# Four-layer graph attention network with label aggregation and gated update

A Trainium2 kernel in raw Bass, and a series of changes to it. Each change is traced through the code, then its result is given.

The kernel runs 16 rounds, each over two units of two graphs, and every engine but the sync engine walks the same `ORDER` list of steps inside its own `Fori` loop. The sync engine loads inputs and stores `xnat`; the tensor engine does projections, scores and transposes into four PSUM banks per unit. The scalar engine evacuates PSUM and evaluates `Exp` and `Tanh`, the vector engine does masking, row maxima, layer norm and hi/lo splits, and the pool engine scales attention rows and applies gamma and beta. Nearly every buffer exists once per unit. Order between engines comes only from semaphores that are never reset: `Signal.at(it, k)` gives the cumulative count of the k-th increment in round `it`, and `Own` does the same within the vector and pool streams.

## The inputs

The reference program's inputs, by name, type and shape:

~~~text
x: float32 [64, 128, 256]
adj: int32 [64, 128, 128]
L0_gnn_Wq: float32 [256, 256]
L0_gnn_bq: float32 [256]
L0_gnn_Wk: float32 [256, 256]
L0_gnn_bk: float32 [256]
L0_gnn_Wv: float32 [256, 256]
L0_gnn_bv: float32 [256]
L0_gnn_gamma: float32 [256]
L0_gnn_beta: float32 [256]
L1_gnn_Wq: float32 [256, 256]
L1_gnn_Wk: float32 [256, 256]
L1_gnn_Wv: float32 [256, 256]
L1_gnn_Wo: float32 [256, 256]
L1_gnn_bo: float32 [256]
L1_gnn_gamma: float32 [256]
L1_gnn_beta: float32 [256]
L2_gnn_Wq: float32 [256, 256]
L2_gnn_bq: float32 [256]
L2_gnn_Wk: float32 [256, 256]
L2_gnn_bk: float32 [256]
L2_gnn_Wv: float32 [256, 256]
L2_gnn_bv: float32 [256]
L2_gnn_Wo: float32 [256, 256]
L2_gnn_bo: float32 [256]
L2_gnn_gamma: float32 [256]
L2_gnn_beta: float32 [256]
L3_gnn_Wd: float32 [256, 1024]
L3_gnn_bd: float32 [256]
L3_gnn_Wri: float32 [256, 256]
L3_gnn_bri: float32 [256]
L3_gnn_Wrh: float32 [256, 256]
L3_gnn_brh: float32 [256]
L3_gnn_Wzi: float32 [256, 256]
L3_gnn_bzi: float32 [256]
L3_gnn_Wzh: float32 [256, 256]
L3_gnn_bzh: float32 [256]
L3_gnn_Wni: float32 [256, 256]
L3_gnn_bni: float32 [256]
L3_gnn_Wnh: float32 [256, 256]
L3_gnn_bnh: float32 [256]
L3_gnn_gamma: float32 [256]
L3_gnn_beta: float32 [256]
~~~

## The kernel

This version passes the check below.

~~~python
from contextlib import ExitStack
import numpy as np
import concourse.bass as bass
from concourse import mybir
P = 128
GRAPHS = 64
D = 256
NC = D // P
HEADS = 8
HD = D // HEADS
HC = P // HD
LABELS = 4
G = 2
UNITS = 2
ROUNDS = GRAPHS // (G * UNITS)
GN = G * P
LN_EPS = 1e-5
DEG_EPS = 1e-8
ALPHA = 0.1
HOPS = 4
ALU = mybir.AluOpType
ACT = mybir.ActivationFunctionType
AX_X = mybir.AxisListType.X
F32 = mybir.dt.float32
F32R = mybir.dt.float32r
I32 = mybir.dt.int32
SLOTS = ["q0", "k0", "v0", "q2", "k2", "v2", "d0", "d1", "d2", "d3",
         "ri", "zi", "ni", "rh", "zh", "nh"]
LOADED = len(SLOTS)
SLOT = {n: i for i, n in enumerate(SLOTS + ["g1", "vo1"])}
COLS = ["bq0", "bk0", "bv0", "bq2", "bk2", "bv2", "bd", "bri", "brh", "bzi", "bzh", "bni", "bnh",
        "gamma0", "beta0", "gamma1", "beta1", "gamma2", "beta2"]
COL = {n: NC * i for i, n in enumerate(COLS)}
ROWS = ["gamma0", "beta0", "gamma1", "beta1", "gamma2", "beta2", "gamma3", "beta3", "bo1", "bo2"]
ROW = {n: i for i, n in enumerate(ROWS)}
class Signal:
    def __init__(self, sems, per_round):
        self.sem, self.per_round = sems, per_round
    def __getitem__(self, u):
        return self.sem[u]
    def at(self, it, k):
        return it * self.per_round + k
class Own:
    def __init__(self, sem, per_round):
        self.sem, self.per_round, self.used = sem, per_round, 0
    def next(self, it):
        self.used += 1
        return it * self.per_round + self.used
DVE_OWN = 190
POOL_OWN = 8
def gnn_program(nc, x, xt, adj, weights, l1_weights, wo2, cols, rows, out):
    ctx = ExitStack()
    with ctx:
        def sb(name, shape, dt=F32):
            return ctx.enter_context(nc.sbuf_tensor(name, shape, dt))
        def sem(name):
            return ctx.enter_context(nc.semaphore(name))
        def per_unit(name, shape, dt=F32):
            return [sb(f"{name}_{u}", shape, dt) for u in range(UNITS)]
        def aliased(name, over, shape, dt):
            return [nc.alloc_sbuf_tensor_at(f"{name}_{u}", shape, dt, offset=nc.lookup_mloc(over[u]).addr) for u in range(UNITS)]
        ident = sb("ident", [P, P])
        w_hi = sb("w_hi", [P, len(SLOT), NC, D], F32R)
        w_lo = sb("w_lo", [P, len(SLOT), NC, D], F32R)
        wo2_sb = sb("wo2_sb", [P, NC, D])
        col = sb("col", [P, NC * len(COLS)])
        half = sb("half", [P, 2 * NC])
        row = sb("row", [P, len(ROWS), D])
        fill = sb("fill", [P, 3])
        magic = sb("magic", [P, G], I32)
        pidle = sb("pidle", [P, 1])
        psink = [sb(f"psink_{u}", [P, 1]) for u in range(2)]
        x_in = per_unit("x_in", [P, G, D])
        xt_in = per_unit("xt_in", [P, NC, G, P])
        adj_in = per_unit("adj_in", [P, G, P], I32)
        absent = per_unit("absent", [P, G, P], I32)
        adj_f = per_unit("adj_f", [P, G, P])
        xT = per_unit("xT", [P, NC, GN])
        xT_hi = per_unit("xT_hi", [P, NC, GN], F32R)
        xT_lo = per_unit("xT_lo", [P, NC, GN], F32R)
        xnat = per_unit("xnat", [P, G, D])
        y = per_unit("y", [P, G, D])
        qT = per_unit("qT", [P, NC, GN])
        kT = per_unit("kT", [P, NC, GN])
        vT = per_unit("vT", [P, NC, GN])
        vnat = per_unit("vnat", [P, G, D])
        kblk = per_unit("kblk", [P, NC, G, HC, P])
        E = per_unit("E", [P, G, NC, HC, P])
        PT = per_unit("PT", [P, G, NC, HC, P])
        wT = per_unit("wT", [P, G, LABELS, P])
        oT_hi = per_unit("oT_hi", [P, NC, GN], F32R)
        oT_lo = per_unit("oT_lo", [P, NC, GN], F32R)
        nmax = per_unit("nmax", [P, G, NC, HC])
        rmax = per_unit("rmax", [P, G, NC, HC])
        esum = per_unit("esum", [P, G, NC, HC])
        rsum = per_unit("rsum", [P, G, NC, HC])
        cnt = per_unit("cnt", [P, G, LABELS])
        rcnt = per_unit("rcnt", [P, G, LABELS])
        stats = per_unit("stats", [P, G, 6])
        mv = per_unit("mv", [P, G, 2])
        var = per_unit("var", [P, G])
        rstd = per_unit("rstd", [P, G])
        seed = per_unit("seed", [P, G], I32)
        nt = per_unit("nt", [P, G])
        zT, rT = kT, kT
        agg_hi = aliased("agg_hi", E, [P, NC, LABELS, G, P], F32R)
        agg_lo = aliased("agg_lo", PT, [P, NC, LABELS, G, P], F32R)
        ps = [[ctx.enter_context(nc.psum_tensor(f"bank_{u}_{b}", [P, 512], F32)) for b in range(4)]
              for u in range(UNITS)]
        def signal(name, per_round):
            return Signal([sem(f"{name}_{u}") for u in range(UNITS)], per_round)
        loaded = signal("loaded", 4 * 16)
        adj_ready = signal("adj_ready", 1)
        x0_hi = signal("x0_hi", 1)
        xt32 = signal("xt32", 3)
        xt_ready = signal("xt_ready", 4)
        proj = signal("proj", 8)
        q_ready = signal("q_ready", 3)
        k_ready = signal("k_ready", 2)
        kblk_ready = signal("kblk_ready", 2)
        v_ready = signal("v_ready", 2)
        vback = signal("vback", 2)
        vn_ready = signal("vn_ready", 3)
        s_ready = signal("s_ready", 9)
        max_ready = signal("max_ready", 9)
        exp_ready = signal("exp_ready", 9)
        r_ready = signal("r_ready", 9)
        e_ready = signal("e_ready", 9)
        p_t = signal("p_t", 9)
        pt_ready = signal("pt_ready", 9)
        o_t = signal("o_t", 10)
        zt_ready = signal("zt_ready", 10)
        back = signal("back", 11)
        z_ready = signal("z_ready", 6)
        nrm_ready = signal("nrm_ready", 4)
        n_t = signal("n_t", 3)
        xn_ready = signal("xn_ready", 4)
        wm_cnt = signal("wm_cnt", 1)
        wm_ready = signal("wm_ready", 1)
        w_t = signal("w_t", 2)
        wt_ready = signal("wt_ready", 2)
        agg = signal("agg", 4)
        agg_hi_ready = signal("agg_hi_ready", 4)
        agg_lo_ready = signal("agg_lo_ready", 4)
        out_t = signal("out_t", 1)
        out32 = signal("out32", 1)
        out_ready = signal("out_ready", 1)
        gates = signal("gates", 3)
        gate_ready = signal("gate_ready", 3)
        r_used = signal("r_used", 1)
        mixed = signal("mixed", 1)
        mixed_t = signal("mixed_t", 1)
        stored = signal("stored", 16)
        w_loaded = [sem(f"w_loaded_{j}") for j in range(LOADED // 4 + 1)]
        c_loaded, w_split, w_read, l1_prod, consts = (
            sem(n) for n in ("c_loaded", "w_split", "w_read", "l1_prod", "consts"))
        wmade = sem("wmade")
        dve_own, pool_own = Own(sem("dve_own"), DVE_OWN), Own(sem("pool_own"), POOL_OWN)
        dve_pre, pool_pre = sem("dve_pre"), sem("pool_pre")
        UR = range(UNITS)
        ORDER = [(step, u) for step in
                 ["in", "qkv0", "soft0", "hop0", "hop1", "hop2", "hop3", "norm1", "l1a", "l1b", "norm2",
                  "qkv2", "soft2", "pv2", "norm3", "agg", "out", "gate", "fin"] for u in UR]
        x_v = x.rearrange("(r u g) n d -> r u n g d", u=UNITS, g=G)
        xt_v = xt.rearrange("(r u g) (c p) n -> r u p c g n", u=UNITS, g=G, p=P)
        adj_v = adj.rearrange("(r u g) n m -> r u n g m", u=UNITS, g=G)
        out_v = out.rearrange("(r u g) n d -> r u n g d", u=UNITS, g=G)
        def rowc(name, n=G):
            return row[:, ROW[name]:ROW[name] + 1, :].to_broadcast([P, n, D])
        def colc(name, c):
            return col[:, COL[name] + c:COL[name] + c + 1]
        def flat(t):
            return t[:].rearrange("p a b -> p (a b)")
        stage = [kblk[j][:].rearrange("p c g h n -> p (c g h n)").rearrange("p (s c d) -> p s c d", s=4, c=NC)
                 for j in UR]
        WR = LOADED // 4
        block = ctx.enter_context(nc.Block())
        @block.sync
        def _(sp):
            sp.dma_start(col[:], cols).then_inc(c_loaded, 16)
            sp.dma_start(row[:], rows.unsqueeze(0).to_broadcast([P, len(ROWS), D])).then_inc(c_loaded, 16)
            sp.dma_start(wo2_sb[:], wo2).then_inc(c_loaded, 16)
            for j in range(WR):
                if j >= 2:
                    sp.wait_ge(w_split, j - 1)
                sp.dma_start(stage[j % 2], weights[:, 4 * j:4 * j + 4]).then_inc(w_loaded[j], 16)
            sp.wait_ge(w_split, WR - 1)
            sp.dma_start(stage[WR % 2], l1_weights).then_inc(w_loaded[WR], 16)
            def load(r, u):
                sp.dma_start(x_in[u][:], x_v[r, u]).then_inc(loaded[u], 16)
                for c in range(NC):
                    sp.dma_start(xt_in[u][:, c], xt_v[r, u][:, c]).then_inc(loaded[u], 16)
                sp.dma_start(adj_in[u][:], adj_v[r, u]).then_inc(loaded[u], 16)
            def store(r, u, it):
                sp.wait_ge(xn_ready[u], xn_ready.at(it, 4))
                sp.dma_start(out_v[r, u], xnat[u][:]).then_inc(stored[u], 16)
            for u in UR:
                load(0, u)
            with sp.Fori(0, ROUNDS - 1) as it:
                for u in UR:
                    sp.wait_ge(adj_ready[u], adj_ready.at(it, 1))
                    sp.wait_ge(nrm_ready[u], nrm_ready.at(it, 1))
                    load(it + 1, u)
                for u in UR:
                    store(it, u, it)
            for u in UR:
                store(ROUNDS - 1, u, ROUNDS - 1)
                sp.wait_ge(stored[u], stored.at(ROUNDS, 16))
        @block.tensor
        def _(pe):
            def split_product(o, w, n, xh, xl, first, last, count=1):
                for kc in range(NC):
                    for j, (a, b) in enumerate(((w_hi, xh), (w_hi, xl), (w_lo, xh))):
                        mm = nc.tensor.matmul(o[0], a[:, n, kc, o[1] * P:(o[1] + 1) * P], b(kc),
                                              start=first and kc == 0 and j == 0,
                                              stop=last and kc == NC - 1 and j == 2)
                return mm
            def project(bank, names, u):
                for oc in range(NC):
                    for i, (n, hi, lo) in enumerate(names):
                        mm = split_product((bank[:, oc * GN:(oc + 1) * GN], oc), None, SLOT[n], hi, lo,
                                           i == 0, i == len(names) - 1)
                return mm
            pe.wait_ge(w_loaded[WR], 16)
            s = stage[WR % 2]
            for b, (i, j) in enumerate(((0, 1), (2, 3))):
                for kc in range(NC):
                    for jc in range(NC):
                        mm = nc.tensor.matmul(ps[0][b][:, kc * D:(kc + 1) * D], s[:, i, jc, kc * P:(kc + 1) * P],
                                              s[:, j, jc, :], start=jc == 0, stop=jc == NC - 1)
                mm.then_inc(l1_prod, 1)
            pe.wait_ge(wmade, 1)
            with pe.Fori(0, ROUNDS) as it:
                def x_parts(u):
                    return (lambda kc: xT_hi[u][:, kc, :], lambda kc: xT_lo[u][:, kc, :])
                for step, u in ORDER:
                    b = ps[u]
                    if step in ("qkv0", "qkv2"):
                        L = int(step[-1])
                        a = 0 if L == 0 else 1
                        pe.wait_ge(xt_ready[u], xt_ready.at(it, L + 1))
                        for i, n in enumerate("qkv"):
                            project(b[i], [(f"{n}{L}", *x_parts(u))], u).then_inc(proj[u], 1)
                        pe.wait_ge(v_ready[u], v_ready.at(it, a + 1))
                        for g in range(G):
                            for c in range(NC):
                                mm = nc.tensor.transpose(b[3][:, (g * NC + c) * P:(g * NC + c + 1) * P],
                                                         vT[u][:, c, g * P:(g + 1) * P], ident[:])
                        mm.then_inc(vback[u], 1)
                        pe.wait_ge(q_ready[u], q_ready.at(it, L + 1))
                        pe.wait_ge(kblk_ready[u], kblk_ready.at(it, a + 1))
                        for g in range(G):
                            for c in range(NC):
                                if (g, c) == (1, 1):
                                    pe.wait_ge(vn_ready[u], vn_ready.at(it, L + 1))
                                nc.tensor.matmul(b[g * NC + c][:, :], qT[u][:, c, g * P:(g + 1) * P],
                                                 kblk[u][:, c, g].rearrange("p h n -> p (h n)"),
                                                 start=True, stop=True).then_inc(s_ready[u], 1)
                    if step in ("soft0", "soft2"):
                        k0 = 0 if step == "soft0" else 5
                        for g in range(G):
                            for c in range(NC):
                                k = g * NC + c
                                pe.wait_ge(e_ready[u], e_ready.at(it, k0 + k + 1))
                                for h in range(HC):
                                    mm = nc.tensor.transpose(b[k][:, h * P:(h + 1) * P], E[u][:, g, c, h], ident[:])
                                mm.then_inc(p_t[u], 1)
                    if step[:3] == "hop" or step == "pv2":
                        t = int(step[3]) if step[0] == "h" else HOPS
                        if t == 0:
                            pe.wait_ge(pt_ready[u], pt_ready.at(it, 4))
                        if t == HOPS:
                            pe.wait_ge(pt_ready[u], pt_ready.at(it, 9))
                        for g in range(G):
                            if 0 < t < HOPS:
                                pe.wait_ge(z_ready[u], z_ready.at(it, G * (t - 1) + g + 1))
                            for h in range(HEADS):
                                c, hh = divmod(h, HC)
                                mm = nc.tensor.matmul(b[g][hh * HD:(hh + 1) * HD, c * P:(c + 1) * P],
                                                      vnat[u][:, g, h * HD:(h + 1) * HD], PT[u][:, g, c, hh],
                                                      start=True, stop=True)
                            mm.then_inc(o_t[u], 1)
                        for g in range(G):
                            pe.wait_ge(zt_ready[u], zt_ready.at(it, G * t + g + 1))
                            for c in range(NC):
                                zc = zT[u][:, c, g * P:(g + 1) * P]
                                if t < HOPS:
                                    mm = nc.tensor.transpose(b[2 + g][:, c * P:(c + 1) * P], zc, ident[:])
                                else:
                                    mm = nc.tensor.matmul(b[2 + g][:, 0:D], zc, wo2_sb[:, c, :],
                                                          start=c == 0, stop=c == NC - 1)
                            mm.then_inc(back[u], 1)
                    if step[:4] == "norm":
                        L = int(step[-1])
                        pe.wait_ge(nrm_ready[u], nrm_ready.at(it, L))
                        for c in range(NC):
                            for g in range(G):
                                mm = nc.tensor.transpose(b[0][:, c * GN + g * P:c * GN + (g + 1) * P],
                                                         y[u][:, g, c * P:(c + 1) * P], ident[:])
                        mm.then_inc(n_t[u], 1)
                    if step == "l1a":
                        pe.wait_ge(xt_ready[u], xt_ready.at(it, 2))
                        project(b[0], [("g1", *x_parts(u))], u).then_inc(proj[u], 1)
                        n = SLOT["vo1"]
                        for g in range(G):
                            for c in range(NC):
                                xs = slice(g * P, (g + 1) * P)
                                for j, (a, w) in enumerate(((xT_hi, w_hi), (xT_lo, w_hi), (xT_hi, w_lo))):
                                    mm = nc.tensor.matmul(b[1][:, g * D:(g + 1) * D], a[u][:, c, xs], w[:, n, c, :],
                                                          start=c == 0 and j == 0, stop=c == NC - 1 and j == 2)
                        mm.then_inc(proj[u], 1)
                        pe.wait_ge(q_ready[u], q_ready.at(it, 2))
                        for g in range(G):
                            for c in range(NC):
                                xs = slice(g * P, (g + 1) * P)
                                mm = nc.tensor.matmul(b[2][:, g * P:(g + 1) * P], qT[u][:, c, xs], xT[u][:, c, xs],
                                                      start=c == 0, stop=c == NC - 1)
                        mm.then_inc(s_ready[u], 1)
                    if step == "l1b":
                        pe.wait_ge(e_ready[u], e_ready.at(it, 5))
                        for g in range(G):
                            mm = nc.tensor.transpose(b[3][:, g * P:(g + 1) * P], E[u][:, g, 0, 0], ident[:])
                        mm.then_inc(p_t[u], 1)
                        pe.wait_ge(pt_ready[u], pt_ready.at(it, 5))
                        pe.wait_ge(vn_ready[u], vn_ready.at(it, 2))
                        for g in range(G):
                            mm = nc.tensor.matmul(b[0][:, g * D:(g + 1) * D], PT[u][:, g, 0, 0], vnat[u][:, g, :],
                                                  start=True, stop=True)
                        mm.then_inc(back[u], 1)
                    if step == "agg":
                        pe.wait_ge(wm_ready[u], wm_ready.at(it, 1))
                        pe.wait_ge(xt_ready[u], xt_ready.at(it, 4))
                        for g in range(G):
                            for d in range(LABELS):
                                mm = nc.tensor.transpose(b[g][:, d * P:(d + 1) * P], E[u][:, g, 0, d], ident[:])
                            mm.then_inc(w_t[u], 1)
                        pe.wait_ge(xn_ready[u], xn_ready.at(it, 3))
                        pe.wait_ge(wt_ready[u], wt_ready.at(it, 2))
                        for g in range(G):
                            for c in range(NC):
                                nc.tensor.matmul(b[g * NC + c][:, :], xnat[u][:, g, c * P:(c + 1) * P],
                                                 wT[u][:, g].rearrange("p d n -> p (d n)"),
                                                 start=True, stop=True).then_inc(agg[u], 1)
                    if step == "out":
                        pe.wait_ge(agg_lo_ready[u], agg_lo_ready.at(it, 4))
                        project(b[0], [(f"d{d}",
                                        (lambda kc, d=d: agg_hi[u][:, kc, d].rearrange("p g n -> p (g n)")),
                                        (lambda kc, d=d: agg_lo[u][:, kc, d].rearrange("p g n -> p (g n)")))
                                       for d in range(LABELS)], u).then_inc(out_t[u], 1)
                        project(b[3], [("nh", *x_parts(u))], u)
                    if step == "gate":
                        o_parts = (lambda kc: oT_hi[u][:, kc, :], lambda kc: oT_lo[u][:, kc, :])
                        pe.wait_ge(out_ready[u], out_ready.at(it, 1))
                        project(b[1], [("rh", *x_parts(u)), ("ri", *o_parts)], u).then_inc(gates[u], 1)
                        project(b[2], [("zh", *x_parts(u)), ("zi", *o_parts)], u).then_inc(gates[u], 1)
                        project(b[0], [("ni", *o_parts)], u).then_inc(gates[u], 1)
                    if step == "fin":
                        pe.wait_ge(mixed[u], mixed.at(it, 1))
                        for g in range(G):
                            for c in range(NC):
                                mm = nc.tensor.transpose(b[1][:, g * D + c * P:g * D + (c + 1) * P],
                                                         qT[u][:, c, g * P:(g + 1) * P], ident[:])
                        mm.then_inc(mixed_t[u], 1)
        @block.scalar
        def _(act):
            for j in range(WR):
                act.wait_ge(w_loaded[j], 16)
                nc.scalar.activation(w_hi[:, 4 * j:4 * j + 4].rearrange("p s c d -> p (s c d)"),
                                     stage[j % 2].rearrange("p s c d -> p (s c d)"), ACT.Copy).then_inc(w_read, 1)
            for b, (n, scale) in enumerate((("g1", float(D) ** -0.5), ("vo1", 1.0))):
                act.wait_ge(l1_prod, b + 1)
                nc.scalar.activation(w_hi[:, SLOT[n]].rearrange("p c d -> p (c d)"), ps[0][b][:, :], ACT.Copy,
                                     scale=scale).then_inc(w_read, 1)
            act.wait_ge(wmade, 1)
            with act.Fori(0, ROUNDS) as it:
                for step, u in ORDER:
                    b = ps[u]
                    if step == "in":
                        act.wait_ge(loaded[u], loaded.at(it, 64))
                        nc.scalar.activation(adj_f[u][:], adj_in[u][:], ACT.Copy)
                        nc.scalar.activation(flat(xT_hi[u]), xt_in[u][:].rearrange("p c g n -> p (c g n)"),
                                             ACT.Copy).then_inc(x0_hi[u], 1)
                    if step in ("qkv0", "qkv2"):
                        L = int(step[-1])
                        p0 = 0 if L == 0 else 5
                        for i, (n, t, ready, k) in enumerate((("q", qT, q_ready, L + 1),
                                                             ("k", kT, k_ready, L // 2 + 1),
                                                             ("v", vT, v_ready, L // 2 + 1))):
                            act.wait_ge(proj[u], proj.at(it, p0 + i + 1))
                            for c in range(NC):
                                a = nc.scalar.activation(t[u][:, c, :], b[i][:, c * GN:(c + 1) * GN], ACT.Identity,
                                                         bias=colc(f"b{n}{L}", c))
                            a.then_inc(ready[u], 1)
                        act.wait_ge(vback[u], vback.at(it, L // 2 + 1))
                        nc.scalar.activation(flat(vnat[u]), b[3][:, :], ACT.Copy).then_inc(vn_ready[u], 1)
                    if step in ("soft0", "soft2"):
                        k0 = 0 if step == "soft0" else 5
                        scale = 1.0 if step == "soft0" else float(HD) ** -0.5
                        for k in range(G * NC):
                            g, c = divmod(k, NC)
                            act.wait_ge(max_ready[u], max_ready.at(it, k0 + k + 1))
                            for h in range(HC):
                                a = nc.scalar.activation(E[u][:, g, c, h], b[k][:, h * P:(h + 1) * P], ACT.Exp,
                                                         bias=nmax[u][:, g, c, h:h + 1], scale=scale,
                                                         accum_out=esum[u][:, g, c, h:h + 1])
                            a.then_inc(exp_ready[u], 1)
                        for k in range(G * NC):
                            g, c = divmod(k, NC)
                            act.wait_ge(p_t[u], p_t.at(it, k0 + k + 1))
                            nc.scalar.activation(PT[u][:, g, c].rearrange("p h n -> p (h n)"), b[k][:, :],
                                                 ACT.Copy).then_inc(pt_ready[u], 1)
                    if step[:3] == "hop" and step != "hop3":
                        t = int(step[3])
                        for g in range(G):
                            act.wait_ge(back[u], back.at(it, G * t + g + 1))
                            nc.scalar.activation(vnat[u][:, g, :], b[2 + g][:, 0:D], ACT.Copy).then_inc(z_ready[u], 1)
                    if step[:4] == "norm":
                        L = int(step[-1])
                        act.wait_ge(n_t[u], n_t.at(it, L))
                        for c in range(NC):
                            a = nc.scalar.activation(xT[u][:, c, :], b[0][:, c * GN:(c + 1) * GN], ACT.Identity,
                                                     bias=colc(f"beta{L - 1}", c), scale=colc(f"gamma{L - 1}", c))
                        a.then_inc(xt32[u], 1)
                    if step == "l1a":
                        act.wait_ge(proj[u], proj.at(it, 4))
                        nc.scalar.activation(flat(qT[u]), b[0][:, :], ACT.Copy).then_inc(q_ready[u], 1)
                        act.wait_ge(proj[u], proj.at(it, 5))
                        nc.scalar.activation(flat(vnat[u]), b[1][:, :], ACT.Copy).then_inc(vn_ready[u], 1)
                    if step == "l1b":
                        act.wait_ge(max_ready[u], max_ready.at(it, 5))
                        for g in range(G):
                            a = nc.scalar.activation(E[u][:, g, 0, 0], b[2][:, g * P:(g + 1) * P], ACT.Exp,
                                                     bias=nmax[u][:, g, 0, 0:1], accum_out=esum[u][:, g, 0, 0:1])
                        a.then_inc(exp_ready[u], 1)
                        act.wait_ge(p_t[u], p_t.at(it, 5))
                        nc.scalar.activation(PT[u][:, :, 0, 0], b[3][:, 0:GN].rearrange("p (g n) -> p g n", g=G),
                                             ACT.Copy).then_inc(pt_ready[u], 1)
                    if step == "agg":
                        for g in range(G):
                            act.wait_ge(w_t[u], w_t.at(it, g + 1))
                            nc.scalar.activation(wT[u][:, g].rearrange("p d n -> p (d n)"), b[g][:, :],
                                                 ACT.Copy).then_inc(wt_ready[u], 1)
                        for k in range(G * NC):
                            g, c = divmod(k, NC)
                            act.wait_ge(agg[u], agg.at(it, k + 1))
                            nc.scalar.activation(agg_hi[u][:, c, :, g, :],
                                                 b[k][:, :].rearrange("p (d n) -> p d n", d=LABELS),
                                                 ACT.Copy).then_inc(agg_hi_ready[u], 1)
                    if step == "out":
                        act.wait_ge(out_t[u], out_t.at(it, 1))
                        for c in range(NC):
                            a = nc.scalar.activation(qT[u][:, c, :], b[0][:, c * GN:(c + 1) * GN], ACT.Relu,
                                                     bias=colc("bd", c))
                        a.then_inc(out32[u], 1)
                    if step == "gate":
                        for i, t in enumerate((rT, vT)):
                            act.wait_ge(gates[u], gates.at(it, i + 1))
                            for c in range(NC):
                                a = nc.scalar.activation(t[u][:, c, :], b[i + 1][:, c * GN:(c + 1) * GN], ACT.Tanh,
                                                         bias=half[:, NC * i + c:NC * i + c + 1], scale=0.5)
                            a.then_inc(gate_ready[u], 1)
                        act.wait_ge(r_used[u], r_used.at(it, 1))
                        for c in range(NC):
                            v = vnat[u][:, c, :]
                            a = nc.scalar.activation(v, v, ACT.Tanh, bias=colc("bni", c))
                        a.then_inc(gate_ready[u], 1)
        @block.gpsimd
        def _(pool):
            own = pool_own
            nc.gpsimd.memset(pidle[:], 0.0)
            nc.gpsimd.memset(ident[:], 0.0).then_inc(pool_pre, 1)
            pool.wait_ge(pool_pre, 1)
            nc.gpsimd.affine_select(out=ident[:], in_=ident[:], compare_op=ALU.not_equal, fill=1.0, base=0,
                                    pattern=[[-1, P]], channel_multiplier=1).then_inc(consts, 1)
            for u in UR:
                pool.sem_inc(stored[u], 16)
            pool.wait_ge(wmade, 1)
            with pool.Fori(0, ROUNDS) as it:
                def scale_shift(u, gamma, beta):
                    nc.gpsimd.tensor_tensor(xnat[u][:], y[u][:], rowc(gamma), ALU.mult).then_inc(own.sem, 1)
                    pool.wait_ge(own.sem, own.next(it))
                    return nc.gpsimd.tensor_tensor(xnat[u][:], xnat[u][:], rowc(beta), ALU.add)
                for step, u in ORDER:
                    if step == "in":
                        pool.wait_ge(loaded[u], loaded.at(it, 64))
                        nc.gpsimd.tensor_tensor(psink[u][:], pidle[:], pidle[:], ALU.mult)
                        nc.gpsimd.tensor_scalar(absent[u][:], adj_in[u][:], 0.0, None, ALU.is_equal)\
                            .then_inc(adj_ready[u], 1)
                    if step in ("soft0", "soft2", "l1b"):
                        k0 = {"soft0": 0, "l1b": 4, "soft2": 5}[step]
                        for k in range(1 if step == "l1b" else G * NC):
                            g, c = divmod(k, NC)
                            pool.wait_ge(r_ready[u], r_ready.at(it, k0 + k + 1))
                            if step == "l1b":
                                e, r = E[u][:, :, 0, 0], rsum[u][:, :, 0, 0:1].to_broadcast([P, G, P])
                            else:
                                e, r = E[u][:, g, c], rsum[u][:, g, c].unsqueeze(2).to_broadcast([P, HC, P])
                            nc.gpsimd.tensor_tensor(e, e, r, ALU.mult).then_inc(e_ready[u], 1)
                    if step[:4] == "norm":
                        L = int(step[-1])
                        pool.wait_ge(nrm_ready[u], nrm_ready.at(it, L))
                        if L == 1:
                            pool.wait_ge(stored[u], stored.at(it, 16))
                        scale_shift(u, f"gamma{L - 1}", f"beta{L - 1}").then_inc(xn_ready[u], 1)
                    if step == "agg":
                        pool.wait_ge(wm_cnt[u], wm_cnt.at(it, 1))
                        for g in range(G):
                            w = E[u][:, g, 0]
                            a = nc.gpsimd.tensor_tensor(w, w, rcnt[u][:, g].unsqueeze(2).to_broadcast([P, LABELS, P]),
                                                        ALU.mult)
                        a.then_inc(wm_ready[u], 1)
                    if step == "fin":
                        pool.wait_ge(nrm_ready[u], nrm_ready.at(it, 4))
                        scale_shift(u, "gamma3", "beta3").then_inc(xn_ready[u], 1)
                used = own.used
            assert used == POOL_OWN, used
        @block.vector
        def _(dve):
            own = dve_own
            pre = [0]
            def settle(ins):
                pre[0] += 1
                ins.then_inc(dve_pre, 1)
                dve.wait_ge(dve_pre, pre[0])
            for L, v in enumerate((-16384.0, -1e30, -3e38)):
                nc.vector.memset(fill[:, L:L + 1], v)
            dve.wait_ge(c_loaded, 48)
            for i, n in enumerate("rz"):
                for c in range(NC):
                    settle(nc.vector.tensor_tensor(half[:, NC * i + c:NC * i + c + 1], colc(f"b{n}i", c),
                                                   colc(f"b{n}h", c), ALU.add))
            settle(nc.vector.tensor_scalar(half[:], half[:], 0.5, None, ALU.mult))
            for j in range(WR):
                dve.wait_ge(w_read, j + 1)
                nc.vector.tensor_tensor(w_lo[:, 4 * j:4 * j + 4].rearrange("p s c d -> p (s c d)"),
                                        stage[j % 2].rearrange("p s c d -> p (s c d)"),
                                        w_hi[:, 4 * j:4 * j + 4].bitcast(F32).rearrange("p s c d -> p (s c d)"),
                                        ALU.subtract).then_inc(w_split, 1)
            for b, (n, scale) in enumerate((("g1", float(D) ** -0.5), ("vo1", 1.0))):
                dve.wait_ge(w_read, WR + b + 1)
                settle(nc.vector.scalar_tensor_tensor(w_lo[:, SLOT[n]].rearrange("p c d -> p (c d)"), ps[0][b][:, :],
                                                      scale, w_hi[:, SLOT[n]].bitcast(F32).rearrange("p c d -> p (c d)"),
                                                      ALU.mult, ALU.subtract))
            dve.wait_ge(consts, 1)
            for u in UR:
                settle(nc.vector.memset(kblk[u][:], 0.0))
            nc.vector.memset(magic[:], 0x5F3759DF).then_inc(wmade, 1)
            with dve.Fori(0, ROUNDS) as it:
                def link(ins):
                    ins.then_inc(own.sem, 1)
                    dve.wait_ge(own.sem, own.next(it))
                def layer_norm(u, src):
                    for g in range(G):
                        a = nc.vector.bn_stats(stats[u][:, g, :], src[g])
                    link(a)
                    nc.vector.memset(var[u][:], 0.0)
                    for g in range(G):
                        a = nc.vector.bn_aggr(mv[u][:, g, :], stats[u][:, g, :])
                    link(a)
                    link(nc.vector.tensor_scalar(var[u][:], mv[u][:, :, 1], LN_EPS, None, ALU.add))
                    link(nc.vector.tensor_scalar(seed[u][:], var[u][:].bitcast(I32), 1, None,
                                                 ALU.arith_shift_right))
                    link(nc.vector.tensor_tensor(rstd[u][:].bitcast(I32), magic[:], seed[u][:], ALU.subtract))
                    for _ in range(3):
                        link(nc.vector.scalar_tensor_tensor(nt[u][:], rstd[u][:], -0.5, rstd[u][:], ALU.mult, ALU.mult))
                        link(nc.vector.tensor_tensor(nt[u][:], nt[u][:], var[u][:], ALU.mult))
                        link(nc.vector.scalar_tensor_tensor(rstd[u][:], nt[u][:], 1.5, rstd[u][:], ALU.add, ALU.mult))
                    for g in range(G):
                        a = nc.vector.tensor_scalar(y[u][:, g, :], src[g], mv[u][:, g, 0:1], rstd[u][:, g:g + 1],
                                                    ALU.subtract, ALU.mult)
                    a.then_inc(nrm_ready[u], 1)
                for step, u in ORDER:
                    b = ps[u]
                    if step == "in":
                        dve.wait_ge(x0_hi[u], x0_hi.at(it, 1))
                        nc.vector.tensor_tensor(flat(xT_lo[u]), xt_in[u][:].rearrange("p c g n -> p (c g n)"),
                                                flat(xT_hi[u]).bitcast(F32), ALU.subtract).then_inc(xt_ready[u], 1)
                    if step in ("qkv0", "qkv2"):
                        a = int(step[-1]) // 2
                        dve.wait_ge(k_ready[u], k_ready.at(it, a + 1))
                        for h in range(HC):
                            q = slice(h * HD, (h + 1) * HD)
                            cp = nc.vector.tensor_copy(kblk[u][q, :, :, h, :],
                                                       kT[u][q].rearrange("p c (g n) -> p c g n", g=G))
                        cp.then_inc(kblk_ready[u], 1)
                    if step in ("soft0", "soft2", "l1b"):
                        k0 = {"soft0": 0, "l1b": 4, "soft2": 5}[step]
                        L = {"soft0": 0, "l1b": 1, "soft2": 2}[step]
                        scale = {"soft0": 1.0, "l1b": 1.0, "soft2": float(HD) ** -0.5}[step]
                        if step == "soft0":
                            dve.wait_ge(adj_ready[u], adj_ready.at(it, 1))
                        ks = range(1 if step == "l1b" else G * NC)
                        def views(k):
                            g, c = divmod(k, NC)
                            if step == "l1b":
                                return (b[2][:, 0:GN].rearrange("p (g n) -> p g n", g=G), absent[u][:],
                                        rmax[u][:, :, 0, 0], nmax[u][:, :, 0, 0], esum[u][:, :, 0, 0],
                                        rsum[u][:, :, 0, 0], G)
                            return (b[k][:, :].rearrange("p (h n) -> p h n", h=HC),
                                    absent[u][:, g:g + 1, :].to_broadcast([P, HC, P]),
                                    rmax[u][:, g, c], nmax[u][:, g, c], esum[u][:, g, c], rsum[u][:, g, c], HC)
                        for k in ks:
                            s, m, mx, nm, _, _, n = views(k)
                            dve.wait_ge(s_ready[u], s_ready.at(it, k0 + k + 1))
                            nc.vector.memset(mx, 0.0)
                            link(nc.vector.copy_predicated(s, m, fill[:, L:L + 1].unsqueeze(2).to_broadcast([P, n, P])))
                            link(nc.vector.tensor_reduce(mx, s, AX_X, ALU.max))
                            nc.vector.tensor_scalar(nm, mx, -2.0 if L == 2 else -1.0, scale / 2 if L == 2 else 1.0,
                                                    ALU.mult, ALU.mult).then_inc(max_ready[u], 1)
                        for k in ks:
                            _, _, _, _, es, rs, _ = views(k)
                            dve.wait_ge(exp_ready[u], exp_ready.at(it, k0 + k + 1))
                            if step == "soft0":
                                link(nc.vector.reciprocal(rs, es))
                                nc.vector.tensor_scalar(rs, rs, 1.0 - ALPHA, None, ALU.mult).then_inc(r_ready[u], 1)
                            else:
                                nc.vector.reciprocal(rs, es).then_inc(r_ready[u], 1)
                    if step[:3] == "hop" or step == "pv2":
                        t = int(step[3]) if step[0] == "h" else HOPS
                        for g in range(G):
                            dve.wait_ge(o_t[u], o_t.at(it, G * t + g + 1))
                            o = b[g][:, 0:D].rearrange("p (c n) -> p c n", c=NC)
                            z = zT[u][:, :, g * P:(g + 1) * P]
                            if t < HOPS:
                                a = nc.vector.scalar_tensor_tensor(z, vT[u][:, :, g * P:(g + 1) * P], ALPHA, o,
                                                                   ALU.mult, ALU.add)
                            else:
                                a = nc.vector.tensor_copy(z, o)
                            a.then_inc(zt_ready[u], 1)
                        if t >= HOPS - 1:
                            if t == HOPS:
                                dve.wait_ge(xn_ready[u], xn_ready.at(it, 2))
                            for g in range(G):
                                dve.wait_ge(back[u], back.at(it, (G * t if t < HOPS else G * t + 1) + g + 1))
                                res = x_in[u] if t < HOPS else xnat[u]
                                a = nc.vector.tensor_tensor(y[u][:, g, :], b[2 + g][:, 0:D], res[:, g, :], ALU.add)
                            link(a)
                            if t == HOPS:
                                link(nc.vector.tensor_tensor(y[u][:], y[u][:], rowc("bo2"), ALU.add))
                    if step == "l1b":
                        dve.wait_ge(xn_ready[u], xn_ready.at(it, 1))
                        dve.wait_ge(back[u], back.at(it, 9))
                        link(nc.vector.tensor_tensor(flat(y[u]), b[0][:, :], flat(xnat[u]), ALU.add))
                        link(nc.vector.tensor_tensor(y[u][:], y[u][:], rowc("bo1"), ALU.add))
                    if step[:4] == "norm":
                        L = int(step[-1])
                        layer_norm(u, [y[u][:, g, :] for g in range(G)])
                        dve.wait_ge(xt32[u], xt32.at(it, L))
                        link(nc.vector.tensor_copy(flat(xT_hi[u]), flat(xT[u])))
                        nc.vector.tensor_tensor(flat(xT_lo[u]), flat(xT[u]), flat(xT_hi[u]).bitcast(F32),
                                                ALU.subtract).then_inc(xt_ready[u], 1)
                        if L == 3:
                            for d in range(LABELS):
                                a = nc.vector.tensor_scalar(E[u][:, :, 0, d], adj_f[u][:], float(d + 1), None,
                                                            ALU.is_equal)
                            link(a)
                            for g in range(G):
                                a = nc.vector.tensor_reduce(cnt[u][:, g], E[u][:, g, 0], AX_X, ALU.add)
                            link(a)
                            link(nc.vector.tensor_scalar(cnt[u][:], cnt[u][:], DEG_EPS, None, ALU.add))
                            nc.vector.reciprocal(rcnt[u][:], cnt[u][:]).then_inc(wm_cnt[u], 1)
                    if step == "agg":
                        for k in range(G * NC):
                            g, c = divmod(k, NC)
                            dve.wait_ge(agg_hi_ready[u], agg_hi_ready.at(it, k + 1))
                            nc.vector.tensor_tensor(agg_lo[u][:, c, :, g, :],
                                                    b[k][:, :].rearrange("p (d n) -> p d n", d=LABELS),
                                                    agg_hi[u][:, c, :, g, :].bitcast(F32),
                                                    ALU.subtract).then_inc(agg_lo_ready[u], 1)
                    if step == "out":
                        dve.wait_ge(out32[u], out32.at(it, 1))
                        link(nc.vector.tensor_copy(flat(oT_hi[u]), flat(qT[u])))
                        nc.vector.tensor_tensor(flat(oT_lo[u]), flat(qT[u]), flat(oT_hi[u]).bitcast(F32),
                                                ALU.subtract).then_inc(out_ready[u], 1)
                    if step == "gate":
                        dve.wait_ge(gate_ready[u], gate_ready.at(it, 1))
                        link(nc.vector.tensor_scalar(rT[u][:], rT[u][:], 0.5, 0.5, ALU.mult, ALU.add))
                        for c in range(NC):
                            a = nc.vector.scalar_tensor_tensor(vnat[u][:, c, :], b[3][:, c * GN:(c + 1) * GN],
                                                               colc("bnh", c), rT[u][:, c, :], ALU.add, ALU.mult)
                        link(a)
                        dve.wait_ge(gates[u], gates.at(it, 3))
                        nc.vector.tensor_tensor(flat(vnat[u]), b[0][:, :], flat(vnat[u]), ALU.add)\
                            .then_inc(r_used[u], 1)
                        dve.wait_ge(gate_ready[u], gate_ready.at(it, 2))
                        link(nc.vector.tensor_scalar(vT[u][:], vT[u][:], 0.5, 0.5, ALU.mult, ALU.add))
                        dve.wait_ge(gate_ready[u], gate_ready.at(it, 3))
                        link(nc.vector.tensor_tensor(flat(qT[u]), flat(xT[u]), flat(vnat[u]), ALU.subtract))
                        link(nc.vector.tensor_tensor(flat(qT[u]), flat(qT[u]), flat(vT[u]), ALU.mult))
                        nc.vector.tensor_tensor(flat(qT[u]), flat(qT[u]), flat(vnat[u]), ALU.add)\
                            .then_inc(mixed[u], 1)
                    if step == "fin":
                        dve.wait_ge(mixed_t[u], mixed_t.at(it, 1))
                        layer_norm(u, [b[1][:, g * D:(g + 1) * D] for g in range(G)])
                used = own.used
            assert used == DVE_OWN, used
_OUTS = [((GRAPHS, P, D), "float32")]
def kernel(**inputs):
    import concourse.bacc as _bacc
    from concourse.bass_utils import run_bass_kernel_spmd as _run
    def chunked(w):
        return np.asarray(w).reshape(-1, P, D).transpose(1, 0, 2)
    v = {k: np.asarray(a) for k, a in inputs.items()}
    w = [v[f"L0_gnn_W{n}"].T for n in "qkv"] + [v[f"L2_gnn_W{n}"] for n in "qkv"]
    w += [v["L3_gnn_Wd"].T[D * d:D * d + D] for d in range(LABELS)]
    w += [v[f"L3_gnn_W{n}"].T for n in ("ri", "zi", "ni", "rh", "zh", "nh")]
    l1 = [v["L1_gnn_Wq"].T, v["L1_gnn_Wk"].T, v["L1_gnn_Wv"].T, v["L1_gnn_Wo"]]
    vec = {f"b{n}{L}": v[f"L{L}_gnn_b{n}"] for L in (0, 2) for n in "qkv"}
    vec.update({f"b{n}": v[f"L3_gnn_b{n}"] for n in ("d", "ri", "rh", "zi", "zh", "ni", "nh")})
    vec.update({f"{n}{L}": v[f"L{L}_gnn_{n}"] for L in range(4) for n in ("gamma", "beta")})
    vec.update({f"bo{L}": v[f"L{L}_gnn_bo"] for L in (1, 2)})
    arrays = {
        "x": v["x"],
        "xt": v["x"].transpose(0, 2, 1),
        "adj": v["adj"],
        "weights": np.stack([chunked(a) for a in w], axis=1),
        "l1_weights": np.stack([chunked(a) for a in l1], axis=1),
        "wo2": chunked(v["L2_gnn_Wo"]),
        "cols": np.stack([vec[n].reshape(NC, P) for n in COLS]).reshape(-1, P).T,
        "rows": np.stack([vec[n] for n in ROWS]),
    }
    arrays = {f"in_{k}": np.ascontiguousarray(a) for k, a in arrays.items()}
    nc = _bacc.Bacc("TRN2", target_bir_lowering=False, num_devices=1)
    args = [nc.dram_tensor(n, a.shape, mybir.dt.from_np(a.dtype), kind="ExternalInput").ap()
            for n, a in arrays.items()]
    args += [nc.dram_tensor(f"out_{i}", shape, mybir.dt.from_np(np.dtype(dt)), kind="ExternalOutput").ap()
             for i, (shape, dt) in enumerate(_OUTS)]
    gnn_program(nc, *args)
    r = _run(nc, [arrays], core_ids=[0])
    return r.results[0]["out_0"]
~~~

## The check

Each version is built for the chip and then run in the instruction-level simulator with its race detector on. The run must end, and the outputs must be finite and agree with the reference within bounds. A version can fail by a data race (a PSUM bank conflict among them), a semaphore race, a deadlock, NaN or inf, wrong values, a read of memory that it has not written, or a refusal by the build. The simulator fills memory that was never written with NaN and refuses most reads of bytes that still belong to an earlier tile.

## Change 1, to the kernel above

~~~diff
--- before.py
+++ after.py
@@ -205,7 +205,7 @@
                     store(it, u, it)
             for u in UR:
                 store(ROUNDS - 1, u, ROUNDS - 1)
-                sp.wait_ge(stored[u], stored.at(ROUNDS, 16))
+                sp.wait_ge(stored[u], 16 * ROUNDS)
         @block.tensor
         def _(pe):
             def split_product(o, w, n, xh, xl, first, last, count=1):
@@ -472,8 +472,6 @@
             pool.wait_ge(pool_pre, 1)
             nc.gpsimd.affine_select(out=ident[:], in_=ident[:], compare_op=ALU.not_equal, fill=1.0, base=0,
                                     pattern=[[-1, P]], channel_multiplier=1).then_inc(consts, 1)
-            for u in UR:
-                pool.sem_inc(stored[u], 16)
             pool.wait_ge(wmade, 1)
             with pool.Fori(0, ROUNDS) as it:
                 def scale_shift(u, gamma, beta):
@@ -500,7 +498,7 @@
                         L = int(step[-1])
                         pool.wait_ge(nrm_ready[u], nrm_ready.at(it, L))
                         if L == 1:
-                            pool.wait_ge(stored[u], stored.at(it, 16))
+                            pool.wait_ge(stored[u], 16 * it)
                         scale_shift(u, f"gamma{L - 1}", f"beta{L - 1}").then_inc(xn_ready[u], 1)
                     if step == "agg":
                         pool.wait_ge(wm_cnt[u], wm_cnt.at(it, 1))
@@ -605,8 +603,7 @@
                             nc.vector.memset(mx, 0.0)
                             link(nc.vector.copy_predicated(s, m, fill[:, L:L + 1].unsqueeze(2).to_broadcast([P, n, P])))
                             link(nc.vector.tensor_reduce(mx, s, AX_X, ALU.max))
-                            nc.vector.tensor_scalar(nm, mx, -2.0 if L == 2 else -1.0, scale / 2 if L == 2 else 1.0,
-                                                    ALU.mult, ALU.mult).then_inc(max_ready[u], 1)
+                            nc.vector.tensor_scalar(nm, mx, -scale, None, ALU.mult).then_inc(max_ready[u], 1)
                         for k in ks:
                             _, _, _, _, es, rs, _ = views(k)
                             dve.wait_ge(exp_ready[u], exp_ready.at(it, k0 + k + 1))
~~~

The change drops the pool's initial increment of `stored`, lowers the two waits on it to `16 * it` and `16 * ROUNDS`, and computes `nm` with one multiply by `-scale`. Two things are to be checked: whether each `stored[u]` wait covers every store of `xnat[u]` that must have finished there, and whether `nm` keeps the value that the `ACT.Exp` bias needs at `soft0`, `l1b` and `soft2`.

`store` runs 15 times per unit inside `sp.Fori(0, ROUNDS - 1)` and once after it, each adding 16, so `stored[u]` ends at 256 = `16 * ROUNDS`. Only `scale_shift` on the pool writes `xnat[u]`, and its first call in a round is `norm1`, behind `16 * it`. The store of round `it` waits for `xn_ready.at(it, 4)`, which the pool raises after that wait, so only rounds 0 to `it - 1` can have contributed. The Trainium skill's DMA page says the full 16 means that all data has landed. Round 0 waits for 0 and has no earlier store to cover. Both waits therefore cover exactly the needed stores, and each needs only work of earlier rounds or stores already issued.

At `soft0` and `l1b`, `scale` is 1.0, so `-scale` is -1.0, the negated maximum. At `soft2` it is `-(32 ** -0.5)`, matching the `scale=scale` that `ACT.Exp` applies to the scores. `max_ready` is attached to this multiply, which follows the linked `tensor_reduce`, so the bias is complete when read.

Verdict: it passes the check.

Result: the version passed the check.

## Change 2, on top of change 1

~~~diff
--- before.py
+++ after.py
@@ -603,7 +603,8 @@
                             nc.vector.memset(mx, 0.0)
                             link(nc.vector.copy_predicated(s, m, fill[:, L:L + 1].unsqueeze(2).to_broadcast([P, n, P])))
                             link(nc.vector.tensor_reduce(mx, s, AX_X, ALU.max))
-                            nc.vector.tensor_scalar(nm, mx, -scale, None, ALU.mult).then_inc(max_ready[u], 1)
+                            nc.vector.tensor_scalar(nm, mx, -2.0 if L == 2 else -1.0, scale / 2 if L == 2 else 1.0,
+                                                    ALU.mult, ALU.mult).then_inc(max_ready[u], 1)
                         for k in ks:
                             _, _, _, _, es, rs, _ = views(k)
                             dve.wait_ge(exp_ready[u], exp_ready.at(it, k0 + k + 1))
@@ -625,7 +626,9 @@
                                 a = nc.vector.tensor_copy(z, o)
                             a.then_inc(zt_ready[u], 1)
                         if t >= HOPS - 1:
-                            if t == HOPS:
+                            if t == HOPS - 1:
+                                dve.wait_ge(xn_ready[u], 4 * it)
+                            else:
                                 dve.wait_ge(xn_ready[u], xn_ready.at(it, 2))
                             for g in range(G):
                                 dve.wait_ge(back[u], back.at(it, (G * t if t < HOPS else G * t + 1) + g + 1))
~~~

The change returns `nm` to its two-multiply form and makes the vector engine wait for `xn_ready[u]` at `4 * it` before `hop3` writes `y[u]`. Two things are to be checked: whether `xn_ready[u]` reaches `4 * it` without depending on work behind that wait, and whether the pool's `fin` read of `y[u]` from the previous round is finished before `hop3` overwrites it.

`xn_ready[u]` gets four increments a round, from `norm1`, `norm2`, `norm3` and `fin` on the pool. The count `4 * it` is reached by `fin` of round `it - 1`, which waits for `nrm_ready.at(it - 1, 4)`. The vector engine raises that in its own `fin`, ahead of `hop3` of round `it` in its stream. The pool's `16 * it` wait for round `it` stands at `norm1`, after that `fin`; the one in round `it - 1` needs only the stores of rounds up to `it - 2`. In round 0 the count is 0. Nothing behind the new wait feeds it.

In `scale_shift` the multiply reads `y[u]`, and `pool.wait_ge(own.sem, own.next(it))` holds the beta addition until that multiply completes. `xn_ready` hangs on the addition. The Trainium skill's GPSIMD page makes completion require all eight cores, so `4 * it` proves the read over before `hop3` writes `y[u]`.

The `else` branch is `t == HOPS` alone, keeping the `pv2` wait. The constants of `nm` multiply to -1.0, -1.0 and `-scale`.

Verdict: it passes the check.

Result: the version passed the check.

## Change 3, to the kernel above

~~~diff
--- before.py
+++ after.py
@@ -205,7 +205,7 @@
                     store(it, u, it)
             for u in UR:
                 store(ROUNDS - 1, u, ROUNDS - 1)
-                sp.wait_ge(stored[u], stored.at(ROUNDS, 16))
+                sp.wait_ge(stored[u], 16 * ROUNDS)
         @block.tensor
         def _(pe):
             def split_product(o, w, n, xh, xl, first, last, count=1):
~~~

The change lowers the sync engine's closing wait on `stored[u]` from `stored.at(ROUNDS, 16)` to `16 * ROUNDS`, leaving the pool's initial increment in place. Two things are to be checked: whether `stored[u]` can reach `16 * ROUNDS` only after the last store to `out_v` has landed, and whether the pool's wait at `stored.at(it, 16)` still covers the previous round's read of `xnat[u]`.

`pool.sem_inc(stored[u], 16)` still puts 16 into each `stored[u]` before the loops. The `sp.Fori(0, ROUNDS - 1)` loop issues 15 stores per unit, bringing the count to 16 + 15 * 16 = 256. The store after the loop is the sixteenth and raises it to 272. The closing wait now asks for `16 * ROUNDS` = 256, which the fifteenth store already supplies.

That wait even holds nothing back. The last `store` waits for `xn_ready.at(15, 4)`, raised by the pool's `fin` in round 15, and the pool passed `stored.at(15, 16)` = 256 at `norm1` of that round. So 256 is reached before the last store is issued, and the sync engine runs straight through the line while that transfer is in flight.

The pool's wait is intact: `stored.at(it, 16)` is 16 initial counts plus `it` stores, which covers the previous round's read of `xnat[u]`. Its largest threshold is 256, however. No line on any engine waits for the final increment of `stored[0]` or `stored[1]`, so the program ends unordered with the last two writes to `out_v`.

Verdict: it fails with a semaphore race.

Result: the version failed with a semaphore race.

~~~text
SemaphoreRace: The program ends on core 0 but no engine of the core is ordered after these semaphore increments. Wait for each on core 0 before the program ends (a plain Pool drain also waits for Pool's own DMAs):
  semaphore $182 stored_0: SP (I-139) (incremented it to 272)
  semaphore $183 stored_1: SP (I-142) (incremented it to 272)
~~~

## Change 4, to the kernel above

~~~diff
--- before.py
+++ after.py
@@ -628,7 +628,9 @@
                                 a = nc.vector.tensor_copy(z, o)
                             a.then_inc(zt_ready[u], 1)
                         if t >= HOPS - 1:
-                            if t == HOPS:
+                            if t == HOPS - 1:
+                                dve.wait_ge(xn_ready[u], 4 * it)
+                            else:
                                 dve.wait_ge(xn_ready[u], xn_ready.at(it, 2))
                             for g in range(G):
                                 dve.wait_ge(back[u], back.at(it, (G * t if t < HOPS else G * t + 1) + g + 1))
~~~

The change makes the vector engine wait for `xn_ready[u]` at `4 * it` before `hop3` writes `y[u]`, keeping the `pv2` wait under `else`. Two things are to be checked: whether the pool has raised `xn_ready[u]` four times per completed round without needing this round's `hop3`, and whether the previous round's `scale_shift` at `fin` has finished reading `y[u]` before `hop3` writes it.

The pool adds one to `xn_ready[u]` at `norm1`, `norm2`, `norm3` and `fin`, so round `it - 1` closes at `4 * it`. Its `fin` there needs `nrm_ready.at(it - 1, 4)`, which the vector engine raises in `fin` of round `it - 1`, earlier in its own stream than `hop3` of round `it`. The pool's one wait on the sync engine's stores is `stored.at(it - 1, 16)` = `16 * it`: 16 from `pool.sem_inc` plus `it - 1` stores, the last gated by `xn_ready.at(it - 2, 4)`. Round 0 asks `hop3` for 0. The count never depends on the `hop3` that waits for it.

`scale_shift` reads `y[u]` only in its multiply by `rowc(gamma)`. That multiply increments `own.sem`, the pool waits for it, and only then issues the addition that carries `xn_ready`. A count of `4 * it` thus follows the completed read at `fin`, and the write `y[u][:, g, :]` comes after the wait in the vector stream.

Inside `t >= HOPS - 1` only 3 and 4 occur, so `else` is `pv2`, whose threshold `xn_ready.at(it, 2)` stands.

Verdict: it passes the check.

Result: the version passed the check.
